# A change to a kernel

A Trainium2 kernel in Tile for eight cores. Each change is traced through the code before it is run; then its result is given, and at the end why.

## The inputs

From the reference program:

~~~python
kernel_name = 'mk_seq_postln_d1_jaxref_r8_c61703'
_drawn_inputs = setup_float32
def setup_float32(seed: int=0):
    np.random.seed(seed)
    _w = jnp.asarray
    def _L0_attn_setup():
        import jax, jax.numpy as jnp
        import numpy as np
        D_MODEL = 256
        N_HEADS = 16
        HEAD_DIM = D_MODEL // N_HEADS
        ROPE_THETA = 10000.0
        BATCH = 2
        SEQ_LEN = 256
        def _apply_rope(x):
            S = x.shape[2]
            inv_freq = 1.0 / ROPE_THETA ** (jnp.arange(0, HEAD_DIM, 2, dtype=jnp.float32) / HEAD_DIM)
            t = jnp.arange(S, dtype=jnp.float32)
            freqs = jnp.outer(t, inv_freq)
            cos = jnp.cos(freqs)
            sin = jnp.sin(freqs)
            x1 = x[..., 0::2]
            x2 = x[..., 1::2]
            rot = jnp.stack([x1 * cos - x2 * sin, x1 * sin + x2 * cos], axis=-1)
            return rot.reshape(x.shape)
        key = jax.random.key(0)
        ks = jax.random.split(key, 5)
        scale = 1.0 / np.sqrt(D_MODEL)
        x = jax.random.normal(ks[0], (BATCH, SEQ_LEN, D_MODEL), dtype=jnp.float32)
        Wq = jax.random.normal(ks[1], (D_MODEL, D_MODEL), dtype=jnp.float32) * scale
        Wk = jax.random.normal(ks[2], (D_MODEL, D_MODEL), dtype=jnp.float32) * scale
        Wv = jax.random.normal(ks[3], (D_MODEL, D_MODEL), dtype=jnp.float32) * scale
        Wo = jax.random.normal(ks[4], (D_MODEL, D_MODEL), dtype=jnp.float32) * scale
        return {'x': x, 'Wq': Wq, 'Wk': Wk, 'Wv': Wv, 'Wo': Wo}
    _L0_attn_in = _L0_attn_setup()
    def _L0_ffn_setup():
        import jax, jax.numpy as jnp
        import numpy as np
        def _sparsify_2to4(h):
            B, S, I = h.shape
            g = h.reshape(B, S, I // 4, 4)
            a = jnp.abs(g)
            _, idx = jax.lax.top_k(a, 2)
            pos = jnp.arange(4)
            mask = (pos == idx[..., 0:1]) | (pos == idx[..., 1:2])
            return (g * mask.astype(g.dtype)).reshape(B, S, I)
        key = jax.random.key(0)
        k1, k2, k3, k4 = jax.random.split(key, 4)
        B, S, H, I = (4, 256, 256, 1024)
        x = jax.random.normal(k1, (B, S, H), dtype=jnp.float32)
        w_gate = jax.random.normal(k2, (H, I), dtype=jnp.float32) / np.sqrt(H)
        w_up = jax.random.normal(k3, (H, I), dtype=jnp.float32) / np.sqrt(H)
        w_down = jax.random.normal(k4, (I, H), dtype=jnp.float32) / np.sqrt(I)
        return {'x': x, 'w_gate': w_gate, 'w_up': w_up, 'w_down': w_down}
    _L0_ffn_in = _L0_ffn_setup()
    _d = {'L0_attn_x': _L0_attn_in['x'], 'L0_attn_Wq': _L0_attn_in['Wq'], 'L0_attn_Wk': _L0_attn_in['Wk'], 'L0_attn_Wv': _L0_attn_in['Wv'], 'L0_attn_Wo': _L0_attn_in['Wo'], 'L0_ffn_w_gate': _L0_ffn_in['w_gate'], 'L0_ffn_w_up': _L0_ffn_in['w_up'], 'L0_ffn_w_down': _L0_ffn_in['w_down']}
    _x0 = _d['L0_attn_x']
    _d['L0_attn_x'] = jax.random.normal(jax.random.fold_in(jax.random.key(0), 1), (8, 512, 256), dtype=_x0.dtype)
    del _x0
    return _d
def setup_float32(seed=0):
    import zlib
    import numpy as np
    out = dict(_drawn_inputs(seed))
    spreads = {}
    factors = {}
    for name, (base, spread) in spreads.items():
        noise = np.random.default_rng([zlib.crc32(name.encode()), seed]).standard_normal(out[name].shape)
        drawn = base * np.exp(spread * noise) if base else spread * noise
        out[name] = jnp.asarray(drawn.astype(out[name].dtype))
    for name, factor in factors.items():
        out[name] = (out[name] * factor).astype(out[name].dtype)
    return out
def setup_inputs():
    return {k: jnp.asarray(v).astype(jnp.bfloat16) for k, v in setup_float32(0).items()}
~~~

## The kernel

This version passes the check below.

~~~python
import ml_dtypes
import numpy as np
import concourse.bass as bass
from concourse import mybir
from concourse.libnrt import CoreAddress, get_dma_mask_from_physical, logical_to_physical_core_id
BF = mybir.dt.bfloat16
F32 = mybir.dt.float32
ALU = mybir.AluOpType
ACT = mybir.ActivationFunctionType
S, D, NH, HD, I = 512, 256, 16, 16, 1024
NB = 4
def input_shard_spec():
    return {"L0_attn_x": (("core_a", "core_b", "hbm"), None, None)}
def _tables():
    inv = 1.0 / 10000.0 ** (np.arange(0, HD, 2, dtype=np.float64) / HD)
    ang = np.arange(S, dtype=np.float64)[None, :] * inv[:, None]
    cos = np.repeat(np.cos(ang), 2, axis=0)
    sin = np.repeat(np.sin(ang), 2, axis=0)
    rope = np.tile(np.concatenate([cos, sin], 0), (4, 1))
    d = np.zeros((32, 32))
    for j in range(8):
        e, o = 2 * j, 2 * j + 1
        ke = [(e, 1.0), (16 + o, -1.0)]
        ko = [(16 + e, 1.0), (o, 1.0)]
        for src, v in ke:
            d[src, e] += v
            d[src, 16 + o] -= v
        for src, v in ko:
            d[src, o] += v
            d[src, 16 + e] += v
    dd = np.zeros((128, 128))
    for h in range(4):
        dd[32 * h : 32 * h + 32, 32 * h : 32 * h + 32] = d
    return np.concatenate([np.eye(128), dd, rope], 1).astype(ml_dtypes.bfloat16)
def kernel(tc, ins, outs):
    nc = tc.nc
    x, out = ins["L0_attn_x"], outs[0]
    P = 128
    import contextlib
    with contextlib.ExitStack() as st:
        cst = st.enter_context(tc.sbuf_pool(name="cst", bufs=1))
        wk = st.enter_context(tc.sbuf_pool(name="wk", bufs=2))
        pp = st.enter_context(tc.sbuf_pool(name="pp", bufs=1))
        pS = st.enter_context(tc.psum_pool(name="pS", bufs=2))
        pG = st.enter_context(tc.psum_pool(name="pG", bufs=1))
        tab = nc.inline_tensor(_tables(), name="tabs")
        consts = cst.tile([P, 768], BF, name="consts")
        ident, dmat, rope = consts[:, 0:128], consts[:, 128:256], consts[:, 256:768]
        xs = cst.tile([P, NB, D], BF, name="xs")
        wq = cst.tile([P, 2, D], BF, name="wq")
        wkk = cst.tile([P, 2, D], BF, name="wkk")
        wv = cst.tile([P, 2, D], BF, name="wv")
        wo = cst.tile([P, 2, D], BF, name="wo")
        wg = cst.tile([P, 2, I], BF, name="wg")
        wu = cst.tile([P, 2, I], BF, name="wu")
        wd = cst.tile([P, 2, 4, D], BF, name="wd")
        nc.gpsimd.dma_start(consts[:], tab[:, :])
        nc.sync.dma_start(xs[:], x[0].rearrange("(b p) d -> p b d", p=P))
        for t, nm, eng in ((wq, "Wq", nc.scalar), (wkk, "Wk", nc.sync), (wv, "Wv", nc.scalar), (wo, "Wo", nc.sync)):
            eng.dma_start(t[:], ins["L0_attn_" + nm][:, :].rearrange("(b p) d -> p b d", p=P))
        nc.scalar.dma_start(wg[:], ins["L0_ffn_w_gate"][:, :].rearrange("(b p) d -> p b d", p=P))
        nc.sync.dma_start(wu[:], ins["L0_ffn_w_up"][:, :].rearrange("(b p) d -> p b d", p=P))
        nc.sync.dma_start(wd[:], ins["L0_ffn_w_down"][:, :].rearrange("(a j r) h -> j a r h", j=P, r=4))
        vaug = cst.tile([P, NB, NH, HD + 1], BF, name="vaug")
        nc.gpsimd.memset(vaug[:], 1.0)
        qm = cst.tile([P, 4, 4, S], BF, name="qm")
        nc.vector.memset(qm[:].rearrange("p a b c -> p (a b c)").bitcast(mybir.dt.uint32), 0)
        kd = cst.tile([P, 4, S], BF, name="kd")
        mhalf = cst.tile([P, 1], F32, name="mhalf")
        nc.vector.memset(mhalf[:], -0.5)
        xT = cst.tile([P, 2, S], BF, name="xT")
        wqT = cst.tile([P, 2, 2 * D], BF, name="wqT")
        wkT = cst.tile([P, 2, 2 * D], BF, name="wkT")
        wvT = cst.tile([P, 2, D], BF, name="wvT")
        woT = cst.tile([P, 2, D], BF, name="woT")
        def transpose_w(dst, src, n, eng):
            ps = pS.tile([P, 2, n * P], BF, name="tps", tag="s")
            for b in range(n):
                for ib in range(2):
                    nc.tensor.transpose(ps[:, ib, b * P : (b + 1) * P], src[:, b, ib * P : (ib + 1) * P], ident)
            if dst.shape[2] == 2 * n * P:
                for ib in range(2):
                    o4 = dst[:, ib].rearrange("p (h t r) -> p h t r", t=2, r=HD)
                    i4 = ps[:, ib].rearrange("p (h r) -> p h r", r=HD).unsqueeze(2).to_broadcast([P, NH, 2, HD])
                    if ib:
                        nc.scalar.copy(o4, i4)
                    else:
                        nc.vector.tensor_copy(o4, i4)
            elif eng is nc.scalar:
                eng.copy(dst[:], ps[:])
            else:
                eng.tensor_copy(dst[:], ps[:])
        transpose_w(xT, xs, 4, nc.vector)
        transpose_w(wkT, wkk, 2, nc.scalar)
        transpose_w(wqT, wq, 2, nc.vector)
        def dup(wT, ib, g):
            return wT[:, ib, g * P : (g + 1) * P]
        ropeb = rope.rearrange("p (b q) -> p b q", b=NB)
        def proj(blk):
            sl = slice(blk * P, (blk + 1) * P)
            rp = ropeb[:, blk : blk + 1, :].to_broadcast([P, 4, P])
            kps = pS.tile([P, 4, P], F32, name="kps", tag="s")
            for g in range(4):
                for ib in range(2):
                    nc.tensor.matmul(kps[:, g, :], dup(wkT, ib, g), xT[:, ib, sl], start=ib == 0, stop=ib == 1)
            kx = wk.tile([P, 4, P], BF, name="kx")
            nc.vector.tensor_mul(kx[:], kps[:], rp)
            kps2 = pS.tile([P, 4, P], F32, name="kps2", tag="s")
            nc.tensor.matmul(kps2[:], dmat, kx[:], start=True, stop=True)
            nc.scalar.copy(kd[:, :, sl], kps2[:])
            qps = pS.tile([P, 4, P], F32, name="qps", tag="s")
            for g in range(4):
                for ib in range(2):
                    nc.tensor.matmul(qps[:, g, :], dup(wqT, ib, g), xT[:, ib, sl], start=ib == 0, stop=ib == 1)
            qx = wk.tile([P, 4, P], BF, name="qx")
            nc.vector.tensor_mul(qx[:], qps[:], rp)
            for hl in range(4):
                r = slice(32 * hl, 32 * hl + 32)
                nc.vector.tensor_copy(qm[r, :, hl, sl], qx[r, :, :])
        def vproj(blk):
            sl = slice(blk * P, (blk + 1) * P)
            vps = pS.tile([P, D], F32, name="vps", tag="s")
            for ib in range(2):
                nc.tensor.matmul(vps[:], xT[:, ib, sl], wvT[:, ib, :], start=ib == 0, stop=ib == 1)
            nc.scalar.copy(vaug[:, blk, :, 0:HD], vps[:].rearrange("p (h r) -> p h r", h=NH))
        for blk in range(NB):
            proj(blk)
            if blk == 0:
                transpose_w(wvT, wv, 2, nc.scalar)
            vproj(blk)
        transpose_w(woT, wo, 2, nc.vector)
        own = pp.tile([P, NB, D], BF, name="own")
        gat = pp.tile([P, 8, NB, D], BF, name="gat")
        def layernorm(ps, dst, eps_tag):
            stt = wk.tile([P, 6], F32, name="stt")
            mv = wk.tile([P, 2], F32, name="mv")
            ve = wk.tile([P, 1], F32, name="ve")
            rs = wk.tile([P, 1], F32, name="rs")
            nc.vector.bn_stats(stt[:], ps)
            nc.vector.bn_aggr(mv[:], stt[:])
            nc.vector.tensor_scalar_add(ve[:], mv[:, 1:2], 1e-5)
            nc.gpsimd.tensor_tensor(rs[:], ve[:], mhalf[:], ALU.pow)
            nc.vector.tensor_scalar(dst, ps, mv[:, 0:1], rs[:], ALU.subtract, ALU.mult)
        def attention(i):
            o = pG.tile([P, NH, HD + 1], F32, name="o", tag="o")
            sl = slice(i * P, (i + 1) * P)
            pairs = [(g, kb) for g in range(4) for kb in range(i + 1)]
            pts = {}
            for n in range(0, len(pairs), 2):
                two = pairs[n : n + 2]
                sp = pS.tile([P, 2, 4, P], F32, name="sp", tag="s")
                for t, (g, kb) in enumerate(two):
                    nc.tensor.matmul(sp[:, t], kd[:, g, kb * P : (kb + 1) * P], qm[:, g, :, sl], start=True, stop=True)
                pt = wk.tile([P, 2, 4, P], BF, name="pt", bufs=6)
                nc.scalar.activation(pt[:], sp[:], ACT.Exp, scale=0.25)
                for t, (g, kb) in enumerate(two):
                    if kb == i:
                        nc.gpsimd.affine_select(
                            out=pt[:, t], in_=pt[:, t], pattern=[[0, 4], [1, P]], compare_op=ALU.is_ge,
                            fill=0.0, base=0, channel_multiplier=-1,
                        )
                    pts[g, kb] = pt[:, t]
                for g, kb in two:
                    if kb == i:
                        for hl in range(4):
                            h = 4 * g + hl
                            for k2 in range(i + 1):
                                nc.tensor.matmul(o[:, h], pts[g, k2][:, hl], vaug[:, k2, h], start=k2 == 0, stop=k2 == i)
            rec = wk.tile([P, NH, 1], F32, name="rec")
            nc.vector.reciprocal(rec[:], o[:, :, HD : HD + 1])
            at = wk.tile([P, D], BF, name="at")
            nc.vector.tensor_mul(at[:].rearrange("p (h r) -> p h r", h=NH), o[:, :, 0:HD], rec[:].to_broadcast([P, NH, HD]))
            tp = pG.tile([P, 2, P], BF, name="tp", tag="t")
            for b in range(2):
                nc.tensor.transpose(tp[:, b], at[:, b * P : (b + 1) * P], ident)
            aT = wk.tile([P, 2, P], BF, name="aT")
            nc.vector.tensor_copy(aT[:], tp[:])
            z = pG.tile([P, D], F32, name="z", tag="t")
            for b in range(2):
                nc.tensor.matmul(z[:], aT[:, b], woT[:, b], start=b == 0, stop=False)
            for b in range(2):
                nc.tensor.matmul(z[:, b * P : (b + 1) * P], xT[:, b, sl], ident, start=False, stop=b == 1)
            x1 = wk.tile([P, D], BF, name="x1")
            layernorm(z[:], x1[:], "a")
            return x1
        def ffn(i, x1):
            tp = pG.tile([P, 2, P], BF, name="tp2", tag="t")
            for b in range(2):
                nc.tensor.transpose(tp[:, b], x1[:, b * P : (b + 1) * P], ident)
            x1T = wk.tile([P, 2, P], BF, name="x1T")
            nc.vector.tensor_copy(x1T[:], tp[:])
            hks = []
            for jb in range(2):
                G = pG.tile([P, 4, P], F32, name="G", tag="g")
                U = pG.tile([P, 4, P], F32, name="U", tag="u")
                for w, ps in ((wg, G), (wu, U)):
                    for r in range(4):
                        for b in range(2):
                            lhs = w[:, b, jb * 512 + r : (jb + 1) * 512 : 4]
                            nc.tensor.matmul(ps[:, r], lhs, x1T[:, b], start=b == 0, stop=b == 1)
                th = wk.tile([P, 4, P], BF, name="th")
                nc.scalar.activation(th[:], G[:], ACT.Tanh, scale=0.5)
                t1 = wk.tile([P, 4, P], BF, name="t1")
                nc.vector.scalar_tensor_tensor(t1[:], th[:], 1.0, G[:], ALU.add, ALU.mult)
                h = wk.tile([P, 4, P], BF, name="h")
                nc.vector.scalar_tensor_tensor(h[:], t1[:], 0.5, U[:], ALU.mult, ALU.mult)
                a = wk.tile([P, 4, P], BF, name="a")
                nc.vector.tensor_single_scalar(a[:].bitcast(mybir.dt.uint16), h[:].bitcast(mybir.dt.uint16), 0x7FFF, ALU.bitwise_and)
                c = wk.tile([P, 2, P], BF, name="c")
                mm = wk.tile([P, 4, P], BF, name="mm")
                wl = wk.tile([P, 4, P], BF, name="wl")
                dd = wk.tile([P, 1, P], BF, name="dd")
                e = wk.tile([P, 2, P], BF, name="e")
                kp = wk.tile([P, 4, P], BF, name="kp")
                hk = wk.tile([P, 4, P], BF, name="hk", bufs=4)
                ev, od = a[:, 0::2], a[:, 1::2]
                nc.vector.tensor_tensor(c[:], ev, od, ALU.is_ge)
                nc.vector.tensor_tensor(mm[:, 0::3], ev, od, ALU.max)
                nc.vector.tensor_tensor(mm[:, 1:3], ev, od, ALU.min)
                nc.vector.tensor_tensor(wl[:, 0:2], mm[:, 0:2], mm[:, 2:4], ALU.is_ge)
                nc.vector.tensor_tensor(wl[:, 2:4], mm[:, 0:2], mm[:, 2:4], ALU.is_lt)
                nc.vector.tensor_sub(dd[:], wl[:, 0:1], wl[:, 1:2])
                nc.vector.tensor_mul(e[:], c[:], dd[:].to_broadcast([P, 2, P]))
                nc.vector.tensor_add(kp[:, 0::2], wl[:, 1:3], e[:])
                nc.vector.tensor_sub(kp[:, 1::2], wl[:, 0::3], e[:])
                nc.vector.tensor_mul(hk[:], kp[:], h[:])
                hks.append(hk)
            z = pG.tile([P, D], F32, name="z2", tag="t")
            for jb in range(2):
                for r in range(4):
                    nc.tensor.matmul(z[:], hks[jb][:, r], wd[:, jb, r], start=jb + r == 0, stop=False)
            for b in range(2):
                nc.tensor.matmul(z[:, b * P : (b + 1) * P], x1T[:, b], ident, start=False, stop=b == 1)
            layernorm(z[:], own[:, i], "b")
            nc.sync.dma_start(out[0, i * P : (i + 1) * P, :], own[:, i])
        for i in range(NB):
            x1 = attention(i)
            ffn(i, x1)
        with tc.collective(replica_groups=[list(range(8))], shared_outs=[gat[:]], sems=1) as cc:
            (recv,) = cc.sems
            for arm in tc.SwitchCoreId([mybir.EngineType.Pool, mybir.EngineType.SP], n=128):
                rank = arm.logical % 8
                base = arm.logical - rank
                if rank:
                    peer = logical_to_physical_core_id(base, arm.node_id_4)
                    ca = CoreAddress.from_physical(peer)
                    mask = get_dma_mask_from_physical(arm.pa.phys, peer)
                    cc.remote_dma(gat[:, rank], own[:], remote_sem=recv, pid=ca.pnc, routing_id=ca.rid, dma_engine_mask=mask)
                else:
                    cc.wait_entry_barrier(synchronizes=[gat[:]])
                    inc = 0
                    for r in range(1, 8):
                        m = get_dma_mask_from_physical(logical_to_physical_core_id(base + r, arm.node_id_4), arm.pa.phys)
                        inc += bin(m).count("1")
                    cc.wait_inc(recv, inc, acquire=[gat[:]])
                    for r in range(1, 8):
                        nc.sync.dma_start(out[r].rearrange("(b p) d -> p b d", p=P), gat[:, r])
~~~

## The check

Each version is built for the chip and then run in the instruction-level simulator with its race detector on. The run must end, and the outputs must be finite and agree with the reference within bounds. A version can fail by a data race, a semaphore race, a deadlock, NaN or inf, wrong values, a read of memory that it has not written, or a refusal by the build. The simulator fills memory that was never written with NaN and refuses most reads of bytes that still belong to an earlier tile. Tile gives a tile its slot at its first write; tiles of one tag take their slots in the order in which the code first writes them, while other ready work may be reordered; a deadlock over slots is found when the kernel is built.

## Change 1, to the kernel above

~~~diff
--- before.py
+++ after.py
@@ -41,7 +41,7 @@
         cst = st.enter_context(tc.sbuf_pool(name="cst", bufs=1))
         wk = st.enter_context(tc.sbuf_pool(name="wk", bufs=2))
         pp = st.enter_context(tc.sbuf_pool(name="pp", bufs=1))
-        pS = st.enter_context(tc.psum_pool(name="pS", bufs=2))
+        pS = st.enter_context(tc.psum_pool(name="pS", bufs=3))
         pG = st.enter_context(tc.psum_pool(name="pG", bufs=1))
         tab = nc.inline_tensor(_tables(), name="tabs")
         consts = cst.tile([P, 768], BF, name="consts")
@@ -54,93 +54,116 @@
         wg = cst.tile([P, 2, I], BF, name="wg")
         wu = cst.tile([P, 2, I], BF, name="wu")
         wd = cst.tile([P, 2, 4, D], BF, name="wd")
-        nc.gpsimd.dma_start(consts[:], tab[:, :])
-        nc.sync.dma_start(xs[:], x[0].rearrange("(b p) d -> p b d", p=P))
-        for t, nm, eng in ((wq, "Wq", nc.scalar), (wkk, "Wk", nc.sync), (wv, "Wv", nc.scalar), (wo, "Wo", nc.sync)):
-            eng.dma_start(t[:], ins["L0_attn_" + nm][:, :].rearrange("(b p) d -> p b d", p=P))
-        nc.scalar.dma_start(wg[:], ins["L0_ffn_w_gate"][:, :].rearrange("(b p) d -> p b d", p=P))
-        nc.sync.dma_start(wu[:], ins["L0_ffn_w_up"][:, :].rearrange("(b p) d -> p b d", p=P))
+        def rows(nm):
+            return ins["L0_" + nm][:, :].rearrange("(b p) d -> p b d", p=P)
+        nc.sync.dma_start(consts[:, 0:256], tab[:, 0:256])
+        nc.scalar.dma_start(xs[:], x[0].rearrange("(b p) d -> p b d", p=P))
+        nc.sync.dma_start(wkk[:], rows("attn_Wk"))
+        nc.scalar.dma_start(wq[:], rows("attn_Wq"))
+        nc.sync.dma_start(consts[:, 256:768], tab[:, 256:768])
+        nc.sync.dma_start(wv[:], rows("attn_Wv"))
+        nc.sync.dma_start(wo[:], rows("attn_Wo"))
+        nc.sync.dma_start(wg[:], rows("ffn_w_gate"))
+        nc.sync.dma_start(wu[:], rows("ffn_w_up"))
         nc.sync.dma_start(wd[:], ins["L0_ffn_w_down"][:, :].rearrange("(a j r) h -> j a r h", j=P, r=4))
         vaug = cst.tile([P, NB, NH, HD + 1], BF, name="vaug")
-        nc.gpsimd.memset(vaug[:], 1.0)
         qm = cst.tile([P, 4, 4, S], BF, name="qm")
-        nc.vector.memset(qm[:].rearrange("p a b c -> p (a b c)").bitcast(mybir.dt.uint32), 0)
+        U32 = mybir.dt.uint32
+        nc.vector.memset(qm[:, :, :, 0:P].bitcast(U32), 0)
+        nc.vector.memset(qm[:, :, :, P:S].bitcast(U32), 0)
+        nc.gpsimd.memset(vaug[:, :, :, HD : HD + 1], 1.0)
         kd = cst.tile([P, 4, S], BF, name="kd")
-        mhalf = cst.tile([P, 1], F32, name="mhalf")
-        nc.vector.memset(mhalf[:], -0.5)
         xT = cst.tile([P, 2, S], BF, name="xT")
         wqT = cst.tile([P, 2, 2 * D], BF, name="wqT")
         wkT = cst.tile([P, 2, 2 * D], BF, name="wkT")
         wvT = cst.tile([P, 2, D], BF, name="wvT")
         woT = cst.tile([P, 2, D], BF, name="woT")
-        def transpose_w(dst, src, n, eng):
+        def copy(eng, o, i):
+            if eng is nc.scalar:
+                eng.copy(o, i)
+            else:
+                eng.tensor_copy(o, i)
+        def transpose_w(dst, src, blks, eng):
+            n = len(blks)
             ps = pS.tile([P, 2, n * P], BF, name="tps", tag="s")
-            for b in range(n):
-                for ib in range(2):
-                    nc.tensor.transpose(ps[:, ib, b * P : (b + 1) * P], src[:, b, ib * P : (ib + 1) * P], ident)
+            for k, b in enumerate(blks):
+                for ib in range(2):
+                    nc.tensor.transpose(ps[:, ib, k * P : (k + 1) * P], src[:, b, ib * P : (ib + 1) * P], ident)
             if dst.shape[2] == 2 * n * P:
                 for ib in range(2):
                     o4 = dst[:, ib].rearrange("p (h t r) -> p h t r", t=2, r=HD)
                     i4 = ps[:, ib].rearrange("p (h r) -> p h r", r=HD).unsqueeze(2).to_broadcast([P, NH, 2, HD])
-                    if ib:
-                        nc.scalar.copy(o4, i4)
-                    else:
-                        nc.vector.tensor_copy(o4, i4)
-            elif eng is nc.scalar:
-                eng.copy(dst[:], ps[:])
+                    copy(nc.scalar if ib else nc.vector, o4, i4)
             else:
-                eng.tensor_copy(dst[:], ps[:])
-        transpose_w(xT, xs, 4, nc.vector)
-        transpose_w(wkT, wkk, 2, nc.scalar)
-        transpose_w(wqT, wq, 2, nc.vector)
-        def dup(wT, ib, g):
-            return wT[:, ib, g * P : (g + 1) * P]
+                copy(eng, dst, ps[:])
+        transpose_w(xT[:, :, 0:P], xs, [0], nc.vector)
+        transpose_w(wkT, wkk, [0, 1], None)
+        transpose_w(wqT, wq, [0, 1], None)
         ropeb = rope.rearrange("p (b q) -> p b q", b=NB)
-        def proj(blk):
-            sl = slice(blk * P, (blk + 1) * P)
-            rp = ropeb[:, blk : blk + 1, :].to_broadcast([P, 4, P])
+        def proj0():
+            sl = slice(0, P)
+            rp = ropeb[:, 0:1, :].to_broadcast([P, 4, P])
             kps = pS.tile([P, 4, P], F32, name="kps", tag="s")
             for g in range(4):
                 for ib in range(2):
-                    nc.tensor.matmul(kps[:, g, :], dup(wkT, ib, g), xT[:, ib, sl], start=ib == 0, stop=ib == 1)
+                    nc.tensor.matmul(kps[:, g, :], wkT[:, ib, g * P : (g + 1) * P], xT[:, ib, sl], start=ib == 0, stop=ib == 1)
             kx = wk.tile([P, 4, P], BF, name="kx")
             nc.vector.tensor_mul(kx[:], kps[:], rp)
+            qps = pS.tile([P, 4, P], F32, name="qps", tag="s")
+            for g in range(4):
+                for ib in range(2):
+                    nc.tensor.matmul(qps[:, g, :], wqT[:, ib, g * P : (g + 1) * P], xT[:, ib, sl], start=ib == 0, stop=ib == 1)
             kps2 = pS.tile([P, 4, P], F32, name="kps2", tag="s")
             nc.tensor.matmul(kps2[:], dmat, kx[:], start=True, stop=True)
             nc.scalar.copy(kd[:, :, sl], kps2[:])
-            qps = pS.tile([P, 4, P], F32, name="qps", tag="s")
-            for g in range(4):
-                for ib in range(2):
-                    nc.tensor.matmul(qps[:, g, :], dup(wqT, ib, g), xT[:, ib, sl], start=ib == 0, stop=ib == 1)
             qx = wk.tile([P, 4, P], BF, name="qx")
             nc.vector.tensor_mul(qx[:], qps[:], rp)
             for hl in range(4):
                 r = slice(32 * hl, 32 * hl + 32)
                 nc.vector.tensor_copy(qm[r, :, hl, sl], qx[r, :, :])
+        R = S - P
+        qxr = cst.tile([P, 4, R], BF, name="qxr")
+        def proj_rest(gp):
+            gs = slice(2 * gp, 2 * gp + 2)
+            rp = rope[:, P:S].unsqueeze(1).to_broadcast([P, 2, R])
+            kps = pS.tile([P, 2, S], F32, name="kps", tag="s")
+            for t in range(2):
+                g = 2 * gp + t
+                for ib in range(2):
+                    nc.tensor.matmul(kps[:, t, 0:R], wkT[:, ib, g * P : (g + 1) * P], xT[:, ib, P:S], start=ib == 0, stop=ib == 1)
+            kx = wk.tile([P, 2, R], BF, name="kxr")
+            nc.vector.tensor_mul(kx[:], kps[:, :, 0:R], rp)
+            qps = pS.tile([P, 2, S], F32, name="qps", tag="s")
+            for t in range(2):
+                g = 2 * gp + t
+                for ib in range(2):
+                    nc.tensor.matmul(qps[:, t, 0:R], wqT[:, ib, g * P : (g + 1) * P], xT[:, ib, P:S], start=ib == 0, stop=ib == 1)
+            kps2 = pS.tile([P, 2, S], F32, name="kps2", tag="s")
+            for t in range(2):
+                nc.tensor.matmul(kps2[:, t, 0:R], dmat, kx[:, t], start=True, stop=True)
+            nc.scalar.copy(kd[:, gs, P:S], kps2[:, :, 0:R])
+            nc.vector.tensor_mul(qxr[:, gs], qps[:, :, 0:R], rp)
+            for hl in range(4):
+                r = slice(32 * hl, 32 * hl + 32)
+                nc.sync.dma_start(qm[r, gs, hl, P:S], qxr[r, gs, :])
         def vproj(blk):
             sl = slice(blk * P, (blk + 1) * P)
             vps = pS.tile([P, D], F32, name="vps", tag="s")
             for ib in range(2):
                 nc.tensor.matmul(vps[:], xT[:, ib, sl], wvT[:, ib, :], start=ib == 0, stop=ib == 1)
             nc.scalar.copy(vaug[:, blk, :, 0:HD], vps[:].rearrange("p (h r) -> p h r", h=NH))
-        for blk in range(NB):
-            proj(blk)
-            if blk == 0:
-                transpose_w(wvT, wv, 2, nc.scalar)
-            vproj(blk)
-        transpose_w(woT, wo, 2, nc.vector)
         own = pp.tile([P, NB, D], BF, name="own")
-        gat = pp.tile([P, 8, NB, D], BF, name="gat")
-        def layernorm(ps, dst, eps_tag):
+        gat = pp.tile([P, NB, 8, D], BF, name="gat")
+        def layernorm(ps, dst):
             stt = wk.tile([P, 6], F32, name="stt")
             mv = wk.tile([P, 2], F32, name="mv")
-            ve = wk.tile([P, 1], F32, name="ve")
             rs = wk.tile([P, 1], F32, name="rs")
+            nb = wk.tile([P, 1], F32, name="nb")
             nc.vector.bn_stats(stt[:], ps)
             nc.vector.bn_aggr(mv[:], stt[:])
-            nc.vector.tensor_scalar_add(ve[:], mv[:, 1:2], 1e-5)
-            nc.gpsimd.tensor_tensor(rs[:], ve[:], mhalf[:], ALU.pow)
-            nc.vector.tensor_scalar(dst, ps, mv[:, 0:1], rs[:], ALU.subtract, ALU.mult)
+            nc.gpsimd.tensor_scalar(rs[:], mv[:, 1:2], 1e-5, -0.5, ALU.add, ALU.pow)
+            nc.vector.scalar_tensor_tensor(nb[:], mv[:, 0:1], -1.0, rs[:], ALU.mult, ALU.mult)
+            nc.scalar.activation(dst, ps, ACT.Identity, bias=nb[:], scale=rs[:])
         def attention(i):
             o = pG.tile([P, NH, HD + 1], F32, name="o", tag="o")
             sl = slice(i * P, (i + 1) * P)
@@ -151,7 +174,7 @@
                 sp = pS.tile([P, 2, 4, P], F32, name="sp", tag="s")
                 for t, (g, kb) in enumerate(two):
                     nc.tensor.matmul(sp[:, t], kd[:, g, kb * P : (kb + 1) * P], qm[:, g, :, sl], start=True, stop=True)
-                pt = wk.tile([P, 2, 4, P], BF, name="pt", bufs=6)
+                pt = wk.tile([P, 2, 4, P], BF, name="pt", bufs=8)
                 nc.scalar.activation(pt[:], sp[:], ACT.Exp, scale=0.25)
                 for t, (g, kb) in enumerate(two):
                     if kb == i:
@@ -181,7 +204,7 @@
             for b in range(2):
                 nc.tensor.matmul(z[:, b * P : (b + 1) * P], xT[:, b, sl], ident, start=False, stop=b == 1)
             x1 = wk.tile([P, D], BF, name="x1")
-            layernorm(z[:], x1[:], "a")
+            layernorm(z[:], x1[:])
             return x1
         def ffn(i, x1):
             tp = pG.tile([P, 2, P], BF, name="tp2", tag="t")
@@ -189,69 +212,84 @@
                 nc.tensor.transpose(tp[:, b], x1[:, b * P : (b + 1) * P], ident)
             x1T = wk.tile([P, 2, P], BF, name="x1T")
             nc.vector.tensor_copy(x1T[:], tp[:])
-            hks = []
+            h = wk.tile([P, 2, 4, P], BF, name="h")
             for jb in range(2):
-                G = pG.tile([P, 4, P], F32, name="G", tag="g")
-                U = pG.tile([P, 4, P], F32, name="U", tag="u")
-                for w, ps in ((wg, G), (wu, U)):
+                gu = pS.tile([P, 2, 4, P], F32, name="gu", tag="s")
+                for t, w in ((0, wg), (1, wu)):
                     for r in range(4):
                         for b in range(2):
                             lhs = w[:, b, jb * 512 + r : (jb + 1) * 512 : 4]
-                            nc.tensor.matmul(ps[:, r], lhs, x1T[:, b], start=b == 0, stop=b == 1)
+                            nc.tensor.matmul(gu[:, t, r], lhs, x1T[:, b], start=b == 0, stop=b == 1)
                 th = wk.tile([P, 4, P], BF, name="th")
-                nc.scalar.activation(th[:], G[:], ACT.Tanh, scale=0.5)
+                nc.scalar.activation(th[:], gu[:, 0], ACT.Tanh, scale=0.5)
                 t1 = wk.tile([P, 4, P], BF, name="t1")
-                nc.vector.scalar_tensor_tensor(t1[:], th[:], 1.0, G[:], ALU.add, ALU.mult)
-                h = wk.tile([P, 4, P], BF, name="h")
-                nc.vector.scalar_tensor_tensor(h[:], t1[:], 0.5, U[:], ALU.mult, ALU.mult)
-                a = wk.tile([P, 4, P], BF, name="a")
-                nc.vector.tensor_single_scalar(a[:].bitcast(mybir.dt.uint16), h[:].bitcast(mybir.dt.uint16), 0x7FFF, ALU.bitwise_and)
-                c = wk.tile([P, 2, P], BF, name="c")
-                mm = wk.tile([P, 4, P], BF, name="mm")
-                wl = wk.tile([P, 4, P], BF, name="wl")
-                dd = wk.tile([P, 1, P], BF, name="dd")
-                e = wk.tile([P, 2, P], BF, name="e")
-                kp = wk.tile([P, 4, P], BF, name="kp")
-                hk = wk.tile([P, 4, P], BF, name="hk", bufs=4)
-                ev, od = a[:, 0::2], a[:, 1::2]
-                nc.vector.tensor_tensor(c[:], ev, od, ALU.is_ge)
-                nc.vector.tensor_tensor(mm[:, 0::3], ev, od, ALU.max)
-                nc.vector.tensor_tensor(mm[:, 1:3], ev, od, ALU.min)
-                nc.vector.tensor_tensor(wl[:, 0:2], mm[:, 0:2], mm[:, 2:4], ALU.is_ge)
-                nc.vector.tensor_tensor(wl[:, 2:4], mm[:, 0:2], mm[:, 2:4], ALU.is_lt)
-                nc.vector.tensor_sub(dd[:], wl[:, 0:1], wl[:, 1:2])
-                nc.vector.tensor_mul(e[:], c[:], dd[:].to_broadcast([P, 2, P]))
-                nc.vector.tensor_add(kp[:, 0::2], wl[:, 1:3], e[:])
-                nc.vector.tensor_sub(kp[:, 1::2], wl[:, 0::3], e[:])
-                nc.vector.tensor_mul(hk[:], kp[:], h[:])
-                hks.append(hk)
+                nc.vector.scalar_tensor_tensor(t1[:], th[:], 1.0, gu[:, 0], ALU.add, ALU.mult)
+                nc.vector.scalar_tensor_tensor(h[:, jb], t1[:], 0.5, gu[:, 1], ALU.mult, ALU.mult)
+            a = wk.tile([P, 2, 4, P], BF, name="a")
+            c = wk.tile([P, 2, 2, P], BF, name="c")
+            mm = wk.tile([P, 2, 4, P], BF, name="mm")
+            wl = wk.tile([P, 2, 4, P], BF, name="wl")
+            dd = wk.tile([P, 2, 1, P], BF, name="dd")
+            e = wk.tile([P, 2, 2, P], BF, name="e")
+            kp = wk.tile([P, 2, 4, P], BF, name="kp")
+            hk = wk.tile([P, 2, 4, P], BF, name="hk")
+            U16 = mybir.dt.uint16
+            V = nc.vector
+            V.tensor_single_scalar(a[:].bitcast(U16), h[:].bitcast(U16), 0x7FFF, ALU.bitwise_and)
+            ev, od = a[:, :, 0::2], a[:, :, 1::2]
+            V.tensor_tensor(mm[:, :, 0::3], ev, od, ALU.max)
+            V.tensor_tensor(mm[:, :, 1:3], ev, od, ALU.min)
+            V.tensor_tensor(c[:], ev, od, ALU.is_ge)
+            V.tensor_tensor(wl[:, :, 0:2], mm[:, :, 0:2], mm[:, :, 2:4], ALU.is_ge)
+            V.tensor_scalar(wl[:, :, 2:4], wl[:, :, 0:2], -1.0, 1.0, ALU.mult, ALU.add)
+            V.tensor_sub(dd[:], wl[:, :, 0:1], wl[:, :, 1:2])
+            V.tensor_mul(e[:], c[:], dd[:].to_broadcast([P, 2, 2, P]))
+            V.tensor_add(kp[:, :, 0::2], wl[:, :, 1:3], e[:])
+            V.tensor_sub(kp[:, :, 1::2], wl[:, :, 0::3], e[:])
+            for jb in range(2):
+                V.tensor_mul(hk[:, jb], kp[:, jb], h[:, jb])
             z = pG.tile([P, D], F32, name="z2", tag="t")
+            for b in range(2):
+                nc.tensor.matmul(z[:, b * P : (b + 1) * P], x1T[:, b], ident, start=b == 0, stop=False)
             for jb in range(2):
                 for r in range(4):
-                    nc.tensor.matmul(z[:], hks[jb][:, r], wd[:, jb, r], start=jb + r == 0, stop=False)
-            for b in range(2):
-                nc.tensor.matmul(z[:, b * P : (b + 1) * P], x1T[:, b], ident, start=False, stop=b == 1)
-            layernorm(z[:], own[:, i], "b")
+                    nc.tensor.matmul(z[:], hk[:, jb, r], wd[:, jb, r], start=False, stop=(jb, r) == (1, 3))
+            layernorm(z[:], own[:, i])
+        def ship(i):
             nc.sync.dma_start(out[0, i * P : (i + 1) * P, :], own[:, i])
-        for i in range(NB):
-            x1 = attention(i)
-            ffn(i, x1)
-        with tc.collective(replica_groups=[list(range(8))], shared_outs=[gat[:]], sems=1) as cc:
-            (recv,) = cc.sems
             for arm in tc.SwitchCoreId([mybir.EngineType.Pool, mybir.EngineType.SP], n=128):
                 rank = arm.logical % 8
                 base = arm.logical - rank
+                recv = cc.sems[i]
                 if rank:
                     peer = logical_to_physical_core_id(base, arm.node_id_4)
                     ca = CoreAddress.from_physical(peer)
                     mask = get_dma_mask_from_physical(arm.pa.phys, peer)
-                    cc.remote_dma(gat[:, rank], own[:], remote_sem=recv, pid=ca.pnc, routing_id=ca.rid, dma_engine_mask=mask)
+                    cc.remote_dma(gat[:, i, rank], own[:, i], remote_sem=recv, pid=ca.pnc, routing_id=ca.rid, dma_engine_mask=mask)
                 else:
-                    cc.wait_entry_barrier(synchronizes=[gat[:]])
+                    if i == 0:
+                        cc.wait_entry_barrier(synchronizes=[gat[:]])
                     inc = 0
                     for r in range(1, 8):
                         m = get_dma_mask_from_physical(logical_to_physical_core_id(base + r, arm.node_id_4), arm.pa.phys)
                         inc += bin(m).count("1")
-                    cc.wait_inc(recv, inc, acquire=[gat[:]])
-                    for r in range(1, 8):
-                        nc.sync.dma_start(out[r].rearrange("(b p) d -> p b d", p=P), gat[:, r])
+                    cc.wait_inc(recv, inc, acquire=[gat[:, i]])
+                    nc.sync.dma_start(out[1:8, i * P : (i + 1) * P, :].rearrange("r p d -> p r d"), gat[:, i, 1:8])
+        proj0()
+        transpose_w(wvT[:], wv, [0, 1], nc.scalar)
+        vproj(0)
+        transpose_w(xT[:, :, P:S], xs, [1, 2, 3], nc.vector)
+        with tc.collective(replica_groups=[list(range(8))], shared_outs=[gat[:]], sems=NB) as cc:
+            x1s = {}
+            transpose_w(woT[:], wo, [0, 1], nc.vector)
+            x1s[0] = attention(0)
+            for gp in range(2):
+                proj_rest(gp)
+            for b in range(1, NB):
+                vproj(b)
+            for i in range(1, NB):
+                x1s[i] = attention(i)
+                ffn(i - 1, x1s[i - 1])
+                ship(i - 1)
+            ffn(NB - 1, x1s[NB - 1])
+            ship(NB - 1)
~~~

### Trace

1. Inventory, in the diff's order.
- `pS` goes to `bufs=3`.
- The load DMAs are spread over the sync and scalar queues, with `consts` in two parts.
- The `vaug` memset covers only column `HD`; the `qm` memset is split in two; `mhalf` is gone.
- `transpose_w` takes a block list and a sliced `dst`.
- `proj` becomes `proj0` and `proj_rest`, with a new tile `qxr` and eight DMAs into `qm`.
- `gat` becomes `[P, NB, 8, D]`.
- `layernorm` uses a Pool `tensor_scalar` and an Identity activation.
- `pt` has `bufs=8`.
- `ffn` merges G and U into `gu` under tag "s", merges both `jb` halves of the mask, and seeds `z2` from the residual.
- `ship(i)` sends per block on `cc.sems[i]`.
- Compute now runs inside the collective.

2. PSUM space. The largest "s" tile is `sp`, `gu` or `kps` `[P, 2, S]`: 2·512·4 = 4096 bytes, or 2 banks. Three slots take 6 banks. Tag "o" is 16·17·4 = 1088 bytes, 1 bank; tag "t" is 1024 bytes, 1 bank. With "g" and "u" gone the total is 8, which is exactly what PSUM has.

3. Are `consts` and the weights written before use? `consts[:, 0:256]` covers ident and dmat, and `consts[:, 256:768]` covers rope. Each weight tile still has one DMA, and `rows` prefixes "L0_", so "attn_Wk" and "ffn_w_gate" give the old names.

4. `transpose_w` branches.
- `xT[:, :, 0:P]`: n = 1, shape 128 against 256, so plain copy.
- `wkT`: 512 against 512, so the duplicating branch, where `eng=None` is never used.
- `wvT[:]`: 256 against 512, plain. `xT[:, :, P:S]`: 384 against 768, plain.
- The largest bf16 PSUM tile is 2·384·2 = 1536 bytes, one bank.
- In the duplicating branch ACT and DVE read one bank; the two accesses lie in one tile, where Tile serializes two engines on a bank.

5. Is every byte of `vaug` written? `nc.gpsimd.memset(vaug[:, :, :, HD : HD + 1], 1.0)` writes column 16. `vproj(0)` runs before `attention(0)`, and `vproj(1..3)` before `attention(1)`; each writes `0:HD`. `attention(0)` reads only `k2 = 0`. All 17 columns of every block read have a writer.

6. `qm` and `kd`. The memsets cover 0:128 and 128:512, at byte offsets 0 and 256 within rows of 1024 bytes, so uint32 access is aligned. `proj0` writes the diagonal strips of 0:128. In `proj_rest`, gp = 0 fills g = 0, 1 and gp = 1 fills g = 2, 3. The DMA destination `qm[r, gs, hl, P:S]` is `[32, 2, 384]`, and so is `qxr[r, gs, :]`; partitions lie in dim 0 on both sides. The DMA overwrites memset bytes and reads DVE results; both overlaps are tracked on the tiles, and `attention(1)` is traced afterwards, so its matmuls wait for the DMA. `kd[:, gs, P:S]` is filled likewise. Nothing unwritten is read.

7. `proj_rest` operands. Each matmul writes `kps[:, t, 0:R]`, 384 fp32 = 1536 bytes inside a single bank, because the t stride is 512 fp32. Rope is `rope[:, P:S].unsqueeze(1)` broadcast to `[P, 2, 384]`. The DVE multiply has one PSUM input. Columns R:S of the PSUM tile stay unread.

8. Could the three "s" slots deadlock? First writes in `proj0`: kps slot 0, qps slot 1, kps2 slot 2. `kps` frees after `kx`, which needs no later slot; `kps2` frees after the ACT copy; `qps` after `qx`. In `proj_rest` the order is kps, qps, kps2, with the same property. In `ffn` each `gu` is read by th, t1 and h, none of which needs a later "s" tile. The `h` tile spans both `jb` passes but comes from `wk`. In `attention(3)`, 16 pairs make 8 `pt` tiles; group g uses two, so eight slots suffice.

9. Tags "o", "t" and `x1` in the shifted order. The trip i = 1 runs `attention(1)` (tp, z, x1 second slot), then `ffn(0)` (tp2, z2). `x1s[0]` is read by `ffn(0)` before `attention(2)` needs its slot. On trip 3, `attention(3)` reuses the slot of `x1s[1]`, released by `ffn(1)` in trip 2. Tag "t" is tp, z, tp2, z2 in code order, each evacuated by DVE or ACT before the next. No cycle appears.

10. Layernorm. `rs = (var + 1e-5)^-0.5` comes from Pool on SBUF operands only. `nb = mean · -1 · rs`; ACT then gives `rs·ps + nb = (ps - mean)·rs`. The ScalarE page of the Trainium skill allows scale and bias as `[128,1]` pointer operands. Does the Pool, DVE, ACT chain lack an order? Each step reads the tile just written, so Tile inserts the waits.

11. Sparsity mask. `mm[:, :, 0::3]` holds maxima at 0 and 3, and `1:3` holds minima, for both `jb`. `wl[:, :, 2:4] = 1 - wl[:, :, 0:2]` equals `is_lt` for finite values, and 0/1 are exact in bf16. `dd`, `e` and `kp` keep their formulas with one extra leading dim. The widest patterns have three free dims (2, 2, 128), within the three 3-D patterns the Trainium skill gives for `tensor_tensor`. `t1` and `h` each take one PSUM operand. Values agree.

12. `z2` accumulation. At b = 0 `start=True` writes columns 0:128 and clears the written-bits of the whole bank. At b = 1 `start=False` writes 128:256, whose bits are clear. By the PSUM page of the Trainium skill a matmul without `first_mm` overwrites where the bit is clear, so this holds the residual and not stale data. The eight full-width matmuls then add. The two residual matmuls become ready together, and are issued in code order on TensorE, whose matmuls start and complete in program order. Each later full-width write overlaps both. The sum is right.

13. `gu` groups: for each r the start clears the bank's bits, but earlier r regions have finished accumulating. G and U lie in separate banks, so ACT reading `gu[:, 0]` does not collide with PE filling `gu[:, 1]`.

14. `ship`. `recv = cc.sems[i]` with `sems=NB` gives four semaphores, each receiving seven sends and meeting one wait. `inc` sums the mask bits over r = 1..7 as before. No increment of block 1 can satisfy the wait of block 0. `gat[:, i, rank]` and `own[:, i]` are both `[P, 256]`; the output `out[1:8, ...]` as `p r d` is `[128, 7, 256]`, matching `gat[:, i, 1:8]`. `own[:, i+1]` is written while block i is being sent, at different bytes.

15. Could rank 0 block itself? Its waits on Pool or SP may hold back its own masks and layernorms, but the senders need from rank 0 only its readiness at the first barrier. They compute independently, so the waits end. Whether later `remote_dma` calls rely on the barrier at `i == 0` is builder code not printed. On rank 0 that barrier comes first in program order, and `gat` has no other user before the receive.

16. Does enclosing compute in the collective break a builder rule? The lines that would decide are not printed, and this remains the chief uncertainty. Otherwise no fault was found: SBUF growth is small, and every moved read has a writer. The riskiest new access is the remote write into `gat[:, i, rank]`, closed by `cc.wait_inc(recv, inc, acquire=[gat[:, i]])` on a semaphore of its own. The forecast is a pass, with some weight on a semaphore race or a build refusal around the four switches.

Verdict before the run: it passes the check (chance of passing: 79 in 100).

### Result

The version was refused by the build.

~~~text
AssertionError: tensor_scalar on nc.gpsimd: op0=add and op1=pow must each be one of bypass, add, subtract, mult, max, min, is_equal, is_gt, is_ge, is_le, is_lt, the Pool engine's TENSOR_SCALAR op set (neuron-cc: NCC_IXCG966 "Instruction engine check failed (Pool)"; a bit-vector op pair is a Vector-engine-only form there, NCC_IBIR766). not_equal and the bit-vector ops run on nc.vector.tensor_scalar; divide, pow, mod and abs_max on neither engine's tensor_scalar
~~~

## Trying a fix

The build refuses a `tensor_scalar` on `nc.gpsimd` with op0=add and op1=pow, because the Pool op set that the message lists has add but not pow. The only such line is the one that the change put into `layernorm`: `nc.gpsimd.tensor_scalar(rs[:], mv[:, 1:2], 1e-5, -0.5, ALU.add, ALU.pow)`. Step 10 of the trace checked its arithmetic and its memory, but not whether Pool takes the op pair. The message also rules out moving the line to the Vector engine, since pow runs on neither engine's `tensor_scalar`. A repair has to form var + 1e-5 and raise it to -0.5 by accepted forms. The passing kernel did so with `tensor_scalar_add` on Vector and a Pool `tensor_tensor` with `ALU.pow` against `mhalf`, both of which the change removed. Restoring that pair leaves `nb` and the Identity activation intact. The other printed `tensor_scalar`, for `wl`, is on Vector with mult and add; no second place has the slip.

~~~diff
--- before.py
+++ after.py
@@ -73,4 +73,6 @@
         nc.vector.memset(qm[:, :, :, P:S].bitcast(U32), 0)
         nc.gpsimd.memset(vaug[:, :, :, HD : HD + 1], 1.0)
+        mhalf = cst.tile([P, 1], F32, name="mhalf")
+        nc.vector.memset(mhalf[:], -0.5)
         kd = cst.tile([P, 4, S], BF, name="kd")
         xT = cst.tile([P, 2, S], BF, name="xT")
@@ -162,5 +164,7 @@
             nc.vector.bn_stats(stt[:], ps)
             nc.vector.bn_aggr(mv[:], stt[:])
-            nc.gpsimd.tensor_scalar(rs[:], mv[:, 1:2], 1e-5, -0.5, ALU.add, ALU.pow)
+            ve = wk.tile([P, 1], F32, name="ve")
+            nc.vector.tensor_scalar_add(ve[:], mv[:, 1:2], 1e-5)
+            nc.gpsimd.tensor_tensor(rs[:], ve[:], mhalf[:], ALU.pow)
             nc.vector.scalar_tensor_tensor(nb[:], mv[:, 0:1], -1.0, rs[:], ALU.mult, ALU.mult)
             nc.scalar.activation(dst, ps, ACT.Identity, bias=nb[:], scale=rs[:])
~~~

Both restored instructions built in the passing kernel with the same shapes and dtypes, so this refusal goes. `mhalf` and the two `ve` slots add a few bytes per partition and no PSUM. `ve` is read only by the pow that follows, so its slots form no cycle. The refusal came before any simulation, so a fault in `ship`, in compute inside the collective or in the exactly full PSUM may still show; that holds the forecast down. Chance of passing: 77 in 100.

The patched version passed the check.

The run confirms that the refusal is gone and that no second fault hid behind it in the check; the patched version was not run on a chip. The patch cures the fault: no `pow` is left in a `tensor_scalar`, and `rs` keeps its meaning. It gives up the fused Pool instruction, so `ve` again passes from Vector to Pool, while `nb` and the Identity activation stay. No other printed line needs mending.

## Why change 1 failed

The deciding rule comes from the message: each op of a `tensor_scalar` must be in the op set of the engine that runs it, and the test is made while the program is being built. Before the change these lines were protected by their form. The power was a `tensor_tensor` with `mhalf` as its second operand, a different instruction, which the build accepted on Pool.

On a chip. The build refuses this version, so no program exists and nothing reaches a chip.

The trace in hindsight. Step 10 went wrong. It says "`rs = (var + 1e-5)^-0.5` comes from Pool on SBUF operands only", which assumes that the instruction exists in that form. The diff showed the warning: a working `tensor_tensor` with a memory operand `mhalf`, filled with one constant, was removed for an immediate form. A constant tile kept only to feed `pow` is a reason to ask whether the scalar form exists.

Step 16's "no fault was found" therefore fails, and its weight lay on the collective and a semaphore race instead. The patched version keeps the compute inside the collective and the four switches, and it passed.

Step 15 treats rank 0's waits as ones that "may hold back its own masks and layernorms". For `cc.wait_inc` that is false: by default it executes nothing and holds no engine. Later accesses of `gat[:, i]` wait, here the `nc.sync.dma_start` that stores it. That store still waits for the full count, so the conclusion that the waits end rests, as the step says, on senders that compute independently.

To carry over. When a change brings in a `tensor_scalar`, gives one a new op or moves one to another engine, check each of its ALU ops against the op set of that instruction on that engine; `pow` is allowed in the `tensor_scalar` of neither Pool nor Vector.
